# A change to a kernel

A Trainium2 kernel in Tile for eight cores. Each change is traced through the code before it is run; then its result is given, and at the end why.

## The inputs

From the reference program:

~~~python
kernel_name = 'mk_seq_preln_d1_jaxref_r8_fae5c9'
_drawn_inputs = setup_float32
def setup_float32(seed: int=0):
    np.random.seed(seed)
    _w = jnp.asarray
    def _L0_attn_setup():
        import math
        import jax, jax.numpy as jnp
        import numpy as np
        B, T, D = (2, 256, 256)
        H = 16
        HD = D // H
        key = jax.random.key(0)
        k1, k2, k3 = jax.random.split(key, 3)
        x = jax.random.normal(k1, (B, T, D), dtype=jnp.float32)
        w_attn = jax.random.normal(k2, (D, 3 * D), dtype=jnp.float32) * (1.0 / math.sqrt(D))
        w_proj = jax.random.normal(k3, (D, D), dtype=jnp.float32) * (1.0 / math.sqrt(D))
        return {'x': x, 'w_attn': w_attn, 'w_proj': w_proj}
    _L0_attn_in = _L0_attn_setup()
    def _L0_ffn_setup():
        import jax, jax.numpy as jnp
        import numpy as np
        from jax import lax
        H = 256
        I = 128
        E = 32
        K = 4
        SH_I = 256
        EPS = 1e-06
        def _rmsnorm(x, w, eps=EPS):
            var = jnp.mean(jnp.square(x.astype(jnp.float32)), axis=-1, keepdims=True)
            return (x * lax.rsqrt(var + eps)).astype(x.dtype) * w
        key = jax.random.key(0)
        ks = jax.random.split(key, 8)
        s = lambda d: 1.0 / np.sqrt(d)
        return {'x': jax.random.normal(ks[0], (2, 256, H), jnp.float32), 'norm_w': jnp.ones((H,), jnp.float32), 'router_w': jax.random.normal(ks[1], (E, H), jnp.float32) * s(H), 'w1': jax.random.normal(ks[2], (E, H, 2 * I), jnp.float32) * s(H), 'w2': jax.random.normal(ks[3], (E, I, H), jnp.float32) * s(I), 'sg': jax.random.normal(ks[4], (H, SH_I), jnp.float32) * s(H), 'su': jax.random.normal(ks[5], (H, SH_I), jnp.float32) * s(H), 'sd': jax.random.normal(ks[6], (SH_I, H), jnp.float32) * s(SH_I)}
    _L0_ffn_in = _L0_ffn_setup()
    _d = {'L0_attn_x': _L0_attn_in['x'], 'L0_attn_w_attn': _L0_attn_in['w_attn'], 'L0_attn_w_proj': _L0_attn_in['w_proj'], 'L0_ffn_norm_w': _L0_ffn_in['norm_w'], 'L0_ffn_router_w': _L0_ffn_in['router_w'], 'L0_ffn_w1': _L0_ffn_in['w1'], 'L0_ffn_w2': _L0_ffn_in['w2'], 'L0_ffn_sg': _L0_ffn_in['sg'], 'L0_ffn_su': _L0_ffn_in['su'], 'L0_ffn_sd': _L0_ffn_in['sd']}
    _x0 = _d['L0_attn_x']
    _d['L0_attn_x'] = jax.random.normal(jax.random.fold_in(jax.random.key(0), 1), (1, 1024, 256), dtype=_x0.dtype)
    del _x0
    return _d
def setup_float32(seed=0):
    import zlib
    import numpy as np
    out = dict(_drawn_inputs(seed))
    spreads = {'L0_ffn_norm_w': (1.0, 0.2)}
    factors = {}
    for name, (base, spread) in spreads.items():
        noise = np.random.default_rng([zlib.crc32(name.encode()), seed]).standard_normal(out[name].shape)
        drawn = base * np.exp(spread * noise) if base else spread * noise
        out[name] = jnp.asarray(drawn.astype(out[name].dtype))
    for name, factor in factors.items():
        out[name] = (out[name] * factor).astype(out[name].dtype)
    return out
def setup_inputs():
    return {k: jnp.asarray(v).astype(jnp.bfloat16) for k, v in setup_float32(0).items()}
~~~

## The kernel

This version passes the check below.

~~~python
from concourse import mybir
import concourse.bass as bass
ACT = mybir.ActivationFunctionType
ALU = mybir.AluOpType
BF = mybir.dt.bfloat16
F32 = mybir.dt.float32
G8 = [list(range(8))]
E = 32
def input_shard_spec():
    return {"L0_attn_x": (None, ("core_a", "core_b", "hbm"), None)}
def kernel(tc, ins, outs):
    nc = tc.nc
    x, wat, wpr = ins["L0_attn_x"], ins["L0_attn_w_attn"], ins["L0_attn_w_proj"]
    out = outs[0]
    PE, DVE, POOL, SP = mybir.EngineType.PE, mybir.EngineType.DVE, mybir.EngineType.Pool, mybir.EngineType.SP
    ACTE = mybir.EngineType.Activation
    from contextlib import ExitStack
    with ExitStack() as es:
        cst = es.enter_context(tc.sbuf_pool(name="cst", bufs=1))
        wk = es.enter_context(tc.sbuf_pool(name="wk", bufs=1))
        rot = es.enter_context(tc.sbuf_pool(name="rot", bufs=3))
        pbig = es.enter_context(tc.psum_pool(name="pbig", bufs=2))
        pms = es.enter_context(tc.psum_pool(name="pms", bufs=1))
        pacc = es.enter_context(tc.psum_pool(name="pacc", bufs=1))
        es.enter_context(tc.manual_schedule(engines={PE, DVE, POOL, ACTE, SP}))
        xs = cst.tile([128, 256], BF, name="xs")
        nc.sync.dma_start(out=xs[:], in_=x[0])
        watt = cst.tile([128, 2, 768], BF, name="watt")
        nc.scalar.dma_start(out=watt[:], in_=wat[:, :].rearrange("(k p) c -> p k c", p=128))
        rws = cst.tile([E, 256], BF, name="rws")
        nc.sync.dma_start(out=rws[:], in_=ins["L0_ffn_router_w"][:, :])
        nw = cst.tile([128, 2], BF, name="nw")
        nc.sync.dma_start(out=nw[:], in_=ins["L0_ffn_norm_w"][:].rearrange("(k p) -> p k", p=128))
        wpro = cst.tile([128, 2, 256], BF, name="wpro")
        nc.sync.dma_start(out=wpro[:], in_=wpr[:, :].rearrange("(k p) c -> p k c", p=128))
        wd = []
        def wload(o, i, after=None):
            d = nc.sync.dma_start(out=o, in_=i)
            if after is None and len(wd) >= 11:
                after = wd[-4]
            if after is not None:
                tc.add_manual_dep(d.ins, after.ins.name, mybir.DependencyInfo(
                    mybir.DependencyClass.Sync, mybir.DependencyReason.DATA), reason="pace")
            wd.append(d)
        w1 = cst.tile([128, E + 2, 2, 256], BF, name="w1")
        w2 = cst.tile([128, E + 2, 256], BF, name="w2")
        sg = ins["L0_ffn_sg"][:, :].rearrange("(k p) (s c) -> p s k c", p=128, s=2)
        su = ins["L0_ffn_su"][:, :].rearrange("(k p) (s c) -> p s k c", p=128, s=2)
        for s in range(2):
            wload(w1[:, s, :, 0:128], sg[:, s])
            wload(w1[:, s, :, 128:256], su[:, s])
        w1v = ins["L0_ffn_w1"][:, :, :].rearrange("e (k p) c -> p e k c", p=128)
        w2v = ins["L0_ffn_w2"][:, :, :].rearrange("e p c -> p e c")
        wload(w1[:, 2:4], w1v[:, 0:2])
        wload(w2[:, 0:2, :], ins["L0_ffn_sd"][:, :].rearrange("(s p) c -> p s c", p=128))
        wload(w1[:, 4:6], w1v[:, 2:4])
        wsrc = cst.tile([128, 512], BF, name="wsrc")
        nc.vector.memset(wsrc[:], 0.0)
        wps = pacc.tile([128, 512], F32, name="wps", tag="macc")
        def warm_pe(n):
            for _ in range(n):
                nc.tensor.matmul(wps[:], wsrc[:, 0:128], wsrc[:], start=True, stop=True)
        warm_pe(8)
        ident = cst.tile([128, 128], BF, name="ident")
        nc.gpsimd.memset(ident[:], 0.0)
        nc.gpsimd.affine_select(out=ident[:], in_=ident[:], pattern=[[-1, 128]], compare_op=ALU.not_equal,
                                fill=1.0, base=0, channel_multiplier=1)
        mhalf = cst.tile([128, 1], F32, name="mhalf")
        nc.gpsimd.memset(mhalf[:], -0.5)
        cmask = cst.tile([128, 128], BF, name="cmask")
        nc.gpsimd.memset(cmask[:], 3e38)
        nc.gpsimd.affine_select(out=cmask[:], in_=cmask[:], pattern=[[1, 128]], compare_op=ALU.is_ge,
                                fill=0.0, base=0, channel_multiplier=-1)
        vaug = wk.tile([128, 8, 2, 17], BF, name="vaug")
        nc.vector.memset(vaug[:], 1.0)
        qka = wk.tile([64, 2, 8, 128], BF, name="qka")
        nc.vector.memset(qka[0:33, 1].bitcast(F32), 1.0019378662109375)
        nc.vector.memset(qka[0:33, 0], 0.0)
        warm = cst.tile([1, 1], F32, name="warm")
        nc.scalar.activation(warm[:], mhalf[0:1, :], ACT.Exp)
        def tile_on(sl, shape, dt, name):
            return wk.tile([128] + shape, dt, name=name)[sl]
        def ln_stats(src, sl, nm, mul=1.0, eps=1e-5):
            st = tile_on(sl, [6], F32, f"st{nm}")
            nc.vector.bn_stats(st, src)
            mv = tile_on(sl, [2], F32, f"mv{nm}")
            nc.vector.bn_aggr(mv, st)
            ve = tile_on(sl, [1], F32, f"ve{nm}")
            nc.vector.tensor_scalar(ve, mv[:, 1:2], mul, eps, ALU.mult, ALU.add)
            r = tile_on(sl, [1], F32, f"r{nm}")
            nc.gpsimd.tensor_tensor(r, ve, mhalf[sl, :], ALU.pow)
            return mv, r
        mv0, r0 = ln_stats(xs[:], slice(0, 128), "0")
        chunks = [(0, 4), (4, 8)]
        xrx = wk.tile([128, 256], BF, name="xrx")
        yr = [wk.tile([128, 2, 8, 16], BF, name=f"yr{ci}") for ci in range(2)]
        oc = [wk.tile([128, qb - qa, 256], BF, name=f"oc{ci}") for ci, (qa, qb) in enumerate(chunks)]
        cc = es.enter_context(tc.collective(
            replica_groups=G8, shared_outs=[qka[:], vaug[:], xrx[:]] + [t[:] for t in yr] + [t[:] for t in oc], sems=7))
        sqk, sv, sx, sy0, sy1, so0, so1 = cc.sems
        sy, so = (sy0, sy1), (so0, so1)
        inc = cc.remote_dma_broadcast_einops(xrx[:], xs[:], remote_sem=sx, rearrange="R (S i) d -> S (R i) d",
                                             sizes=dict(S=8))
        cc.wait_inc(sx, inc, acquire=[xrx[:]])
        xn = wk.tile([128, 256], BF, name="xn")
        nc.vector.tensor_scalar(xn[:], xs[:], mv0[:, 0:1], r0[:, 0:1], ALU.subtract, ALU.mult)
        xnT = wk.tile([128, 2, 128], BF, name="xnT")
        tp = pms.tile([128, 2, 128], BF, name="tp", tag="ms")
        for k in range(2):
            nc.tensor.transpose(tp[:, k, :], xn[:, k * 128:(k + 1) * 128], ident[:])
        nc.vector.tensor_copy(xnT[:], tp[:])
        qkp = [pbig.tile([128, 2, 128], F32, name=f"qkp{g}", tag="big") for g in range(2)]
        vp = pms.tile([128, 256], F32, name="vp", tag="gb")
        for g in range(2):
            for s in range(2):
                c0 = s * 256 + g * 128
                for k in range(2):
                    nc.tensor.matmul(qkp[g][:, s, :], watt[:, k, c0:c0 + 128], xnT[:, k, :], start=k == 0, stop=k == 1)
        for k in range(2):
            nc.tensor.matmul(vp[:], xnT[:, k, :], watt[:, k, 512:768], start=k == 0, stop=k == 1)
        qk = [wk.tile([128, 2, 128], BF, name=f"qk{g}") for g in range(2)]
        nc.vector.tensor_copy(qk[0][:], qkp[0][:])
        nc.scalar.copy(qk[1][:], qkp[1][:])
        vs = wk.tile([128, 256], BF, name="vs")
        evac = nc.vector.tensor_copy(vs[:], vp[:])
        wload(w2[:, 2:4], w2v[:, 0:2], after=evac)
        wload(w2[:, 4:6], w2v[:, 2:4])
        for b in range(4, E, 2):
            wload(w1[:, 2 + b:4 + b], w1v[:, b:b + 2])
            if b % 4 == 2:
                wload(w2[:, b:b + 4], w2v[:, b - 2:b + 2])
        inc = 0
        for g in range(2):
            inc += cc.remote_dma_broadcast_einops(qka[32 * g + 1:32 * g + 17], qk[g][:], remote_sem=sqk,
                                                  rearrange="R (S p) a t -> S p a R t")
        cc.wait_inc(sqk, inc, acquire=[qka[:]])
        inc = cc.remote_dma_broadcast_einops(vaug[:, :, :, 0:16], vs[:].rearrange("t (g s d) -> t g s d", g=2, s=8),
                                             remote_sem=sv, rearrange="R t g S d -> S t R g d")
        cc.wait_inc(sv, inc, acquire=[vaug[:]])
        rwT = cst.tile([128, 2, E], BF, name="rwT")
        tpr = pms.tile([128, 2, E], BF, name="tpr", tag="ms")
        for k in range(2):
            nc.tensor.transpose(tpr[:, k, :], rws[:, k * 128:(k + 1) * 128], ident[0:E, 0:E])
        nc.vector.tensor_copy(rwT[:], tpr[:])
        yps = {}
        def scores(ci, kb):
            qa, qb = chunks[ci]
            q0 = max(qa, kb)
            N = (qb - q0) * 128
            sp = pbig.tile([128, 2, 512], F32, name="sp", tag="big")
            for h in range(2):
                r = slice(32 * h, 32 * h + 17)
                nc.tensor.matmul(sp[:, h, 0:N], qka[r, 1, kb, :], qka[r, 0, q0:qb, :], start=True, stop=True)
            pt = rot.tile([128, 2, 512], BF, name="pt", tag="pt", bufs=4)
            nc.scalar.activation(pt[:, :, 0:N], sp[:, :, 0:N], ACT.Exp, scale=0.25)
            return pt
        def mask(ci, kb, pt):
            if kb >= chunks[ci][0]:
                nc.vector.tensor_tensor(pt[:, :, 0:128], pt[:, :, 0:128],
                                        cmask[:].unsqueeze(1).broadcast_to([128, 2, 128]), ALU.min)
        def values(ci, kb, pt):
            qa, qb = chunks[ci]
            q0 = max(qa, kb)
            if kb == 0:
                yps[ci] = pacc.tile([128, qb - qa, 2, 17], F32, name=f"yps{ci}", tag="yacc")
            for qt in range(q0, qb):
                for h in range(2):
                    nc.tensor.matmul(yps[ci][:, qt - qa, h, :], pt[:, h, (qt - q0) * 128:(qt - q0 + 1) * 128],
                                     vaug[:, kb, h, :], start=kb == 0 and qt == qa and h == 0, stop=kb == qt,
                                     skip_group_check=True)
        def yout(ci):
            qa, qb = chunks[ci]
            nq = qb - qa
            rec = wk.tile([128, nq, 2, 1], F32, name=f"rec{ci}")
            nc.vector.reciprocal(rec[:], yps[ci][:, :, :, 16:17])
            y = wk.tile([128, nq, 2, 16], BF, name=f"y{ci}")
            nc.vector.tensor_tensor(y[:], yps[ci][:, :, :, 0:16], rec[:].broadcast_to([128, nq, 2, 16]), ALU.mult)
            inc = 0
            for g in range(2):
                inc += cc.remote_dma_broadcast_einops(yr[ci][16 * qa:16 * qb, g], y[:, :, g, :], remote_sem=sy[ci],
                                                      rearrange="R (S i) q d -> S (q i) R d", sizes=dict(S=8))
            cc.wait_inc(sy[ci], inc, acquire=[yr[ci][:]])
        units = [(ci, kb) for ci, (qa, qb) in enumerate(chunks) for kb in range(qb)]
        st = [dict(), dict()]
        def pre(ci):
            c = st[ci]
            qa, qb = chunks[ci]
            T = (qb - qa) * 16
            sl = slice(16 * qa, 16 * qb)
            idt = ident[sl, sl]
            yT = wk.tile([128, 2, T], BF, name=f"yT{ci}")
            tp = pms.tile([128, 2, T], BF, name="tpy", tag="ms")
            for g in range(2):
                nc.tensor.transpose(tp[:, g, :], yr[ci][sl, g], idt)
            yield "T1"
            nc.vector.tensor_copy(yT[:], tp[:])
            yield "T1c"
            pp = pms.tile([128, 256], F32, name="pp", tag="ms")[sl]
            for g in range(2):
                nc.tensor.matmul(pp, yT[:, g, :], wpro[:, g, :], start=g == 0, stop=g == 1)
            x1 = tile_on(sl, [256], F32, f"x1{ci}")
            yield "T2"
            nc.vector.tensor_tensor(x1, pp, xrx[sl], ALU.add)
            s6 = tile_on(sl, [6], F32, f"s6{ci}")
            nc.vector.bn_stats(s6, x1)
            yield "x1"
            mv = tile_on(sl, [2], F32, f"mvc{ci}")
            nc.vector.bn_aggr(mv, s6)
            ve2 = tile_on(sl, [2], F32, f"ve2{ci}")
            r2 = tile_on(sl, [2], F32, f"r2{ci}")
            nc.vector.tensor_scalar(ve2[:, 0:1], mv[:, 1:2], 1.0 + 1e-6, 1e-11, ALU.mult, ALU.add)
            nc.gpsimd.tensor_tensor(r2[:, 0:1], ve2[:, 0:1], mhalf[sl, :], ALU.pow)
            nc.vector.tensor_scalar(ve2[:, 1:2], mv[:, 1:2], 1e-5, None, ALU.add)
            nc.gpsimd.tensor_tensor(r2[:, 1:2], ve2[:, 1:2], mhalf[sl, :], ALU.pow)
            yield "stats"
            h0 = tile_on(sl, [256], BF, f"h0{ci}")
            nc.vector.tensor_scalar(h0, x1, mv[:, 0:1], r2[:, 0:1], ALU.subtract, ALU.mult)
            yield "h0"
            tph = pms.tile([128, 2, T], BF, name="tph", tag="ms")
            for k in range(2):
                nc.tensor.transpose(tph[:, k, :], h0[:, k * 128:(k + 1) * 128], idt)
            yield "T3"
            hT = c["hT"] = wk.tile([128, 2, T], BF, name=f"hT{ci}")
            nc.vector.tensor_tensor(hT[:], tph[:], nw[:].unsqueeze(2).broadcast_to([128, 2, T]), ALU.mult)
            yield "hT"
            lp = pms.tile([128, E], F32, name="lp", tag="ms")[sl]
            for k in range(2):
                nc.tensor.matmul(lp, hT[:, k, :], rwT[:, k, :], start=k == 0, stop=k == 1)
            yield "router"
            top = tile_on(sl, [8], F32, f"top{ci}")
            nc.vector.max(top, lp)
            nm = tile_on(sl, [1], F32, f"nm{ci}")
            nc.vector.tensor_scalar(nm, top[:, 0:1], -1.0, None, ALU.mult)
            ex = tile_on(sl, [E], F32, f"ex{ci}")
            nc.scalar.activation(ex, lp, ACT.Exp, bias=nm[:, 0:1])
            yield "ex"
            gs = tile_on(sl, [1], F32, f"gs{ci}")
            gm = tile_on(sl, [E], F32, f"gm{ci}")
            nc.vector.scalar_tensor_tensor(gm, lp, top[:, 3:4], ex, ALU.is_ge, ALU.mult, accum_out=gs)
            gr = tile_on(sl, [1], F32, f"gr{ci}")
            nc.vector.reciprocal(gr, gs)
            gt = tile_on(sl, [E], BF, f"gt{ci}")
            nc.vector.tensor_scalar(gt, gm, gr[:, 0:1], 0.5, ALU.mult, ALU.mult)
            yield "gt"
            tg = pms.tile([E, T], BF, name="tg", tag="ms")
            nc.tensor.transpose(tg[:], gt, idt)
            yield "T5"
            gT = c["gT"] = wk.tile([E, T], BF, name=f"gT{ci}")
            nc.vector.tensor_copy(gT[:], tg[:])
            yield "gT"
            res = c["res"] = tile_on(sl, [256], F32, f"res{ci}")
            nc.gpsimd.tensor_scalar(res, x1, mv[:, 0:1], r2[:, 1:2], ALU.subtract, ALU.mult)
            nc.gpsimd.tensor_tensor(res, res, x1, ALU.add)
            yield "res"
        GE = 8
        groups = [(0, 2)] + [(e, min(GE, E + 2 - e)) for e in range(2, E + 2, GE)]
        bufs = {}
        def moe_up(g):
            ci, gi = seq[g]
            e, n = groups[gi]
            gu = pbig.tile([128, 2, GE, 64], F32, name="gu", tag="big")
            bufs[g] = dict(gu=gu)
            for s in range(2):
                for j in range(n):
                    for k in range(2):
                        nc.tensor.matmul(gu[:, s, j, :], w1[:, e + j, k, s * 128:(s + 1) * 128], st[ci]["hT"][:, k, :],
                                         start=k == 0, stop=k == 1)
        def moe_tanh(g):
            n, b = groups[seq[g][1]][1], bufs[g]
            b["th"] = rot.tile([128, GE, 64], BF, name="th", tag="th")
            nc.scalar.activation(b["th"][:, 0:n], b["gu"][:, 0, 0:n], ACT.Tanh, scale=0.5)
            b["u"] = rot.tile([128, GE, 64], BF, name="u", tag="u")
            nc.scalar.copy(b["u"][:, 0:n], b["gu"][:, 1, 0:n])
        def moe_silu(g):
            n, b = groups[seq[g][1]][1], bufs[g]
            b["a"] = rot.tile([128, GE, 64], BF, name="a", tag="a")
            nc.vector.scalar_tensor_tensor(b["a"][:, 0:n], b["th"][:, 0:n], 1.0, b["gu"][:, 0, 0:n], ALU.add, ALU.mult)
        def moe_gates(g):
            ci, gi = seq[g]
            e, n = groups[gi]
            b = bufs[g]
            gb = b["gb"] = pms.tile([128, GE, 64], F32, name="gb", tag="gb")
            for j in range(n):
                nc.tensor.matmul(gb[:, j, :], ident[0:E, e - 2 + j:e - 1 + j].broadcast_to([E, 128]), st[ci]["gT"][:],
                                 start=True, stop=True)
        def moe_gcopy(g):
            n, b = groups[seq[g][1]][1], bufs[g]
            b["gbs"] = rot.tile([128, GE, 64], BF, name="gbs", tag="gbs")
            nc.scalar.copy(b["gbs"][:, 0:n], b["gb"][:, 0:n])
        def moe_mul(g):
            gi = seq[g][1]
            n, b = groups[gi][1], bufs[g]
            a, u = b["a"][:, 0:n], b["u"][:, 0:n]
            if gi == 0:
                nc.vector.scalar_tensor_tensor(a, a, 0.5, u, ALU.mult, ALU.mult)
            else:
                nc.vector.tensor_tensor(a, a, u, ALU.mult)
                nc.vector.tensor_tensor(a, a, b["gbs"][:, 0:n], ALU.mult)
        def moe_down(g):
            ci, gi = seq[g]
            a = bufs[g]["a"]
            c = st[ci]
            e, n = groups[gi]
            if gi == 0:
                c["yacc"] = pacc.tile([128, 2, 64], F32, name=f"yacc{ci}", tag="macc")
            for j in range(n):
                for d in range(2):
                    nc.tensor.matmul(c["yacc"][:, d, :], w2[:, e + j, d * 128:(d + 1) * 128], a[:, j, :],
                                     start=e + j == 0 and d == 0, stop=e + j == E + 1, skip_group_check=True)
        def fin(ci):
            c = st[ci]
            qa, qb = chunks[ci]
            nq = qb - qa
            T = nq * 16
            sl = slice(16 * qa, 16 * qb)
            yT2 = wk.tile([128, 2, T], BF, name=f"yT2{ci}")
            nc.vector.tensor_copy(yT2[:], c["yacc"][:])
            tpo = pms.tile([128, 256], BF, name="tpo", tag="ms")[sl]
            for d in range(2):
                nc.tensor.transpose(tpo[:, d * 128:(d + 1) * 128], yT2[:, d, :], ident[:])
            o = tile_on(sl, [256], BF, f"o{ci}")
            nc.vector.tensor_tensor(o, tpo, c["res"], ALU.add)
            inc = cc.remote_dma_broadcast_einops(oc[ci][:], o, remote_sem=so[ci],
                                                 repeat="R (q i) d -> S (R i) q d", sizes=dict(q=nq))
            cc.wait_inc(so[ci], inc, acquire=[oc[ci][:]])
            nc.sync.dma_start(out=out[0, qa * 128:qb * 128, :].rearrange("(q p) d -> p q d", p=128), in_=oc[ci][:])
        ng = len(groups)
        seq = [(ci, gi) for ci in range(2) for gi in range(ng)]
        moe_ops = dict(u=moe_up, t=moe_tanh, s=moe_silu, g=moe_gates, c=moe_gcopy, m=moe_mul, d=moe_down)
        pts = {}
        preA = pre(0)
        preB = pre(1)
        def run(words):
            for w in words.split():
                if w[0] in "SMV" and w[1] in "AB" and w[2:].isdigit():
                    u = ("AB".index(w[1]), int(w[2:]))
                    if w[0] == "S":
                        pts[u] = scores(*u)
                    elif w[0] == "M":
                        mask(*u, pts[u])
                    else:
                        values(*u, pts.pop(u))
                elif w == "yA":
                    yout(0)
                elif w == "yB":
                    yout(1)
                elif w[:2] in ("a:", "b:"):
                    got = next(preA if w[0] == "a" else preB)
                    assert got == w[2:], (got, w)
                elif w[:2] == "fi":
                    fin("AB".index(w[3]))
                elif w[:1] in moe_ops and w[1:].isdigit():
                    moe_ops[w[:1]](int(w[1:]))
                else:
                    assert w[:4] == "warm", w
                    warm_pe(int(w[4:]))
        run("""SA0 SA1 MA0 MA1 SA2 VA0 MA2 SA3 VA1 MA3 SB0 VA2 VA3 yA SB1 SB2 VB0 SB3 VB1 a:T1 a:T1c SB4 a:T2 VB2 a:x1
               SB5 VB3 a:stats MB4 SB6 VB4 MB5 SB7 VB5 MB6 VB6 a:h0 a:T3 MB7 a:hT VB7 a:router u0 yB a:ex t0 u1 t1
               s0 a:gt m0 a:T5 a:gT g1 c1 s1 a:res m1 u2 t2 s2 b:T1 b:T1c d0 g2 c2 m2 b:T2 b:x1
               u3 t3 d1 s3 b:stats g3 c3 m3 b:h0 u4 t4 d2 b:T3 b:hT s4 g4 c4 b:router b:ex m4 b:gt
               d3 u5 t5 s5 m5 b:T5 b:gT u6 t6 s6 d4 finA g6 c6 m6 b:res
               u7 t7 s7 d5 g7 c7 m7 u8 t8 s8 d6 g8 c8 m8 u9 t9 s9 d7 g9 c9 m9 d8 d9
               finB""")
~~~

## The check

Each version is built for the chip and then run in the instruction-level simulator with its race detector on. The run must end, and the outputs must be finite and agree with the reference within bounds. A version can fail by a data race, a semaphore race, a deadlock, NaN or inf, wrong values, a read of memory that it has not written, or a refusal by the build. The simulator fills memory that was never written with NaN and refuses most reads of bytes that still belong to an earlier tile. Tile gives a tile its slot at its first write; tiles of one tag take their slots in the order in which the code first writes them, while other ready work may be reordered; a deadlock over slots is found when the kernel is built. The race detector takes semaphore waits and drains, with what follows from them, as order. Queue order serves between TensorE's matmuls and transposes, except in the row-tile case below; on another engine it does not order a compute instruction's write after an earlier compute instruction's read, whatever the distance. It also counts as data races, when nothing orders them, two engines on one PSUM bank and 32-partition quadrant, reads included; two matmuls from different row tiles of one tiling mode into one bank and quadrant; and two Pool instructions in which different Q7 cores both read or both write the same 16 partitions, the cores being counted from each operand's start partition. A wait on an engine's compute instruction covers its earlier compute instructions. Most reads of SBUF or PSUM bytes last written under another tensor's name are refused, padding included.

## Change 1, to the kernel above

~~~diff
--- before.py
+++ after.py
@@ -71,6 +71,12 @@
         nc.gpsimd.memset(cmask[:], 3e38)
         nc.gpsimd.affine_select(out=cmask[:], in_=cmask[:], pattern=[[1, 128]], compare_op=ALU.is_ge,
                                 fill=0.0, base=0, channel_multiplier=-1)
+        hsel = cst.tile([128, 8], BF, name="hsel")
+        nc.gpsimd.memset(hsel[:], 1.0)
+        nc.gpsimd.affine_select(out=hsel[:], in_=hsel[:], pattern=[[-16, 8]], compare_op=ALU.is_ge,
+                                fill=0.0, base=0, channel_multiplier=1)
+        nc.gpsimd.affine_select(out=hsel[:], in_=hsel[:], pattern=[[16, 8]], compare_op=ALU.is_ge,
+                                fill=0.0, base=15, channel_multiplier=-1)
         vaug = wk.tile([128, 8, 2, 17], BF, name="vaug")
         nc.vector.memset(vaug[:], 1.0)
         qka = wk.tile([64, 2, 8, 128], BF, name="qka")
@@ -93,11 +99,12 @@
         mv0, r0 = ln_stats(xs[:], slice(0, 128), "0")
         chunks = [(0, 4), (4, 8)]
         xrx = wk.tile([128, 256], BF, name="xrx")
+        nrx = wk.tile([128, 8], BF, name="nrx")
         yr = [wk.tile([128, 2, 8, 16], BF, name=f"yr{ci}") for ci in range(2)]
         oc = [wk.tile([128, qb - qa, 256], BF, name=f"oc{ci}") for ci, (qa, qb) in enumerate(chunks)]
         cc = es.enter_context(tc.collective(
-            replica_groups=G8, shared_outs=[qka[:], vaug[:], xrx[:]] + [t[:] for t in yr] + [t[:] for t in oc], sems=7))
-        sqk, sv, sx, sy0, sy1, so0, so1 = cc.sems
+            replica_groups=G8, shared_outs=[qka[:], vaug[:], xrx[:], nrx[:]] + [t[:] for t in yr] + [t[:] for t in oc], sems=8))
+        sqk, sv, sx, sy0, sy1, so0, so1, sf = cc.sems
         sy, so = (sy0, sy1), (so0, so1)
         inc = cc.remote_dma_broadcast_einops(xrx[:], xs[:], remote_sem=sx, rearrange="R (S i) d -> S (R i) d",
                                              sizes=dict(S=8))
@@ -137,49 +144,128 @@
         inc = cc.remote_dma_broadcast_einops(vaug[:, :, :, 0:16], vs[:].rearrange("t (g s d) -> t g s d", g=2, s=8),
                                              remote_sem=sv, rearrange="R t g S d -> S t R g d")
         cc.wait_inc(sv, inc, acquire=[vaug[:]])
+        nps = pms.tile([128, 2, 2, 8], F32, name="nps", tag="ms")
+        sq = wk.tile([128, 2, 2, 128], BF, name="sq")
+        for g in range(2):
+            nc.vector.tensor_tensor(sq[:, g], qk[g][:], qk[g][:], ALU.mult)
+            for a in range(2):
+                nc.tensor.matmul(nps[:, g, a, :], sq[:, g, a, :], hsel[:], start=True, stop=True)
+        nmax = wk.tile([128, 1], BF, name="nmax")
+        nc.vector.tensor_reduce(nmax[:], nps[:], mybir.AxisListType.XYZ, ALU.max)
+        inc = cc.remote_dma_broadcast_einops(nrx[:].rearrange("p (r f) -> p r f", f=1), nmax[:], remote_sem=sf,
+                                             repeat="R p f -> S p R f")
+        cc.wait_inc(sf, inc, acquire=[nrx[:]])
         rwT = cst.tile([128, 2, E], BF, name="rwT")
         tpr = pms.tile([128, 2, E], BF, name="tpr", tag="ms")
         for k in range(2):
             nc.tensor.transpose(tpr[:, k, :], rws[:, k * 128:(k + 1) * 128], ident[0:E, 0:E])
         nc.vector.tensor_copy(rwT[:], tpr[:])
         yps = {}
+        sps, allpt, ran, exped, masked, summed = {}, {}, [], set(), set(), set()
         def scores(ci, kb):
+            u = (ci, kb)
             qa, qb = chunks[ci]
             q0 = max(qa, kb)
             N = (qb - q0) * 128
-            sp = pbig.tile([128, 2, 512], F32, name="sp", tag="big")
+            sp = sps[u] = pbig.tile([128, 2, 512], F32, name="sp", tag="big")
             for h in range(2):
                 r = slice(32 * h, 32 * h + 17)
                 nc.tensor.matmul(sp[:, h, 0:N], qka[r, 1, kb, :], qka[r, 0, q0:qb, :], start=True, stop=True)
-            pt = rot.tile([128, 2, 512], BF, name="pt", tag="pt", bufs=4)
-            nc.scalar.activation(pt[:, :, 0:N], sp[:, :, 0:N], ACT.Exp, scale=0.25)
-            return pt
-        def mask(ci, kb, pt):
+            ran.append(u)
+        def exps(ci, kb):
+            u = (ci, kb)
+            qa, qb = chunks[ci]
+            N = (qb - max(qa, kb)) * 128
+            if u not in allpt:
+                allpt[u] = rot.tile([128, 2, 512], BF, name="pt", tag="pt", bufs=8)
+            nc.scalar.activation(allpt[u][:, :, 0:N], sps[u][:, :, 0:N], ACT.Exp, scale=0.25)
+            exped.add(u)
+        def mask(ci, kb):
+            u = (ci, kb)
             if kb >= chunks[ci][0]:
-                nc.vector.tensor_tensor(pt[:, :, 0:128], pt[:, :, 0:128],
+                nc.vector.tensor_tensor(allpt[u][:, :, 0:128], allpt[u][:, :, 0:128],
                                         cmask[:].unsqueeze(1).broadcast_to([128, 2, 128]), ALU.min)
-        def values(ci, kb, pt):
+            masked.add(u)
+        def values(ci, kb):
+            u = (ci, kb)
             qa, qb = chunks[ci]
             q0 = max(qa, kb)
-            if kb == 0:
+            if ci not in yps:
                 yps[ci] = pacc.tile([128, qb - qa, 2, 17], F32, name=f"yps{ci}", tag="yacc")
             for qt in range(q0, qb):
                 for h in range(2):
-                    nc.tensor.matmul(yps[ci][:, qt - qa, h, :], pt[:, h, (qt - q0) * 128:(qt - q0 + 1) * 128],
+                    nc.tensor.matmul(yps[ci][:, qt - qa, h, :], allpt[u][:, h, (qt - q0) * 128:(qt - q0 + 1) * 128],
                                      vaug[:, kb, h, :], start=kb == 0 and qt == qa and h == 0, stop=kb == qt,
                                      skip_group_check=True)
+            summed.add(u)
+        ys = {}
         def yout(ci):
             qa, qb = chunks[ci]
             nq = qb - qa
             rec = wk.tile([128, nq, 2, 1], F32, name=f"rec{ci}")
             nc.vector.reciprocal(rec[:], yps[ci][:, :, :, 16:17])
-            y = wk.tile([128, nq, 2, 16], BF, name=f"y{ci}")
+            y = ys[ci] = wk.tile([128, nq, 2, 16], BF, name=f"y{ci}")
             nc.vector.tensor_tensor(y[:], yps[ci][:, :, :, 0:16], rec[:].broadcast_to([128, nq, 2, 16]), ALU.mult)
+        def ysend(ci):
+            qa, qb = chunks[ci]
+            y = ys[ci]
             inc = 0
             for g in range(2):
                 inc += cc.remote_dma_broadcast_einops(yr[ci][16 * qa:16 * qb, g], y[:, :, g, :], remote_sem=sy[ci],
                                                       rearrange="R (S i) q d -> S (q i) R d", sizes=dict(S=8))
             cc.wait_inc(sy[ci], inc, acquire=[yr[ci][:]])
+        def guard(step):
+            if step == 3:
+                red = gd["red"] = wk.tile([128, 1], BF, name="red")
+                nc.vector.tensor_reduce(red[:], nrx[:], mybir.AxisListType.X, ALU.max)
+            elif step == 4:
+                rps = gd["rps"] = pms.tile([1, 128], F32, name="rps", tag="ms")
+                nc.tensor.matmul(rps[:], gd["red"][:], ident[:], start=True, stop=True)
+            elif step == 5:
+                m1 = wk.tile([1, 1], F32, name="m1")
+                nc.vector.tensor_reduce(m1[:], gd["rps"][:], mybir.AxisListType.X, ALU.max)
+                fl = gd["fl"] = wk.tile([1, 1], mybir.dt.int32, name="fl")
+                nc.vector.tensor_scalar(fl[:], m1[:], 280.0, None, ALU.is_gt)
+            elif step == 6:
+                gd["rv"] = nc.values_load(gd["fl"][:], engines=[PE, DVE, POOL, ACTE])
+            else:
+                with tc.If(gd["rv"] > 0):
+                    shift()
+                    for u in list(ran):
+                        scores(*u)
+                        exps(*u)
+                        mask(*u)
+                        if u in summed:
+                            values(*u)
+        def shift():
+            qmask = wk.tile([128, 128], F32, name="qmask")
+            nc.gpsimd.memset(qmask[:], 3e38)
+            nc.gpsimd.affine_select(out=qmask[:], in_=qmask[:], pattern=[[-1, 128]], compare_op=ALU.is_ge,
+                                    fill=-1e30, base=0, channel_multiplier=1)
+            mx = wk.tile([128, 16], F32, name="mx")
+            for h in range(2):
+                r = slice(32 * h, 32 * h + 17)
+                for qt in range(8):
+                    sp = pbig.tile([128, 2, 512], F32, name="sp", tag="big")
+                    n = qt + 1
+                    for b in range(0, n, 4):
+                        w = min(4, n - b)
+                        nc.tensor.matmul(sp[:, b // 4, 0:w * 128], qka[r, 0, qt, :], qka[r, 1, b:b + w, :],
+                                         start=True, stop=True)
+                    d = sp[:, qt // 4, (qt % 4) * 128:(qt % 4 + 1) * 128]
+                    nc.vector.tensor_tensor(d, d, qmask[:], ALU.min)
+                    nc.vector.tensor_reduce(mx[:, 8 * h + qt:8 * h + qt + 1], sp[:].rearrange("p a b -> p (a b)")[:, 0:n * 128],
+                                            mybir.AxisListType.X, ALU.max)
+            nmx = wk.tile([128, 16], BF, name="nmx")
+            nc.vector.tensor_scalar(nmx[:], mx[:], -1.0, None, ALU.mult)
+            for h in range(2):
+                sp = pbig.tile([128, 2, 512], F32, name="sp", tag="big")
+                for qt in range(8):
+                    nc.tensor.matmul(sp[32 * h:32 * h + 1, qt // 4, (qt % 4) * 128:(qt % 4 + 1) * 128],
+                                     nmx[:, 8 * h + qt:8 * h + qt + 1], ident[:], start=True, stop=True)
+                nc.vector.tensor_copy(qka[32 * h:32 * h + 1, 0, :, :],
+                                      sp[32 * h:32 * h + 1].rearrange("p a (b t) -> p (a b) t", t=128))
+        gd = {}
         units = [(ci, kb) for ci, (qa, qb) in enumerate(chunks) for kb in range(qb)]
         st = [dict(), dict()]
         def pre(ci):
@@ -201,18 +287,18 @@
             x1 = tile_on(sl, [256], F32, f"x1{ci}")
             yield "T2"
             nc.vector.tensor_tensor(x1, pp, xrx[sl], ALU.add)
+            yield "x1"
             s6 = tile_on(sl, [6], F32, f"s6{ci}")
             nc.vector.bn_stats(s6, x1)
-            yield "x1"
+            yield "bn"
             mv = tile_on(sl, [2], F32, f"mvc{ci}")
             nc.vector.bn_aggr(mv, s6)
             ve2 = tile_on(sl, [2], F32, f"ve2{ci}")
             r2 = tile_on(sl, [2], F32, f"r2{ci}")
             nc.vector.tensor_scalar(ve2[:, 0:1], mv[:, 1:2], 1.0 + 1e-6, 1e-11, ALU.mult, ALU.add)
+            yield "ag"
             nc.gpsimd.tensor_tensor(r2[:, 0:1], ve2[:, 0:1], mhalf[sl, :], ALU.pow)
-            nc.vector.tensor_scalar(ve2[:, 1:2], mv[:, 1:2], 1e-5, None, ALU.add)
-            nc.gpsimd.tensor_tensor(r2[:, 1:2], ve2[:, 1:2], mhalf[sl, :], ALU.pow)
-            yield "stats"
+            yield "pw"
             h0 = tile_on(sl, [256], BF, f"h0{ci}")
             nc.vector.tensor_scalar(h0, x1, mv[:, 0:1], r2[:, 0:1], ALU.subtract, ALU.mult)
             yield "h0"
@@ -226,11 +312,12 @@
             lp = pms.tile([128, E], F32, name="lp", tag="ms")[sl]
             for k in range(2):
                 nc.tensor.matmul(lp, hT[:, k, :], rwT[:, k, :], start=k == 0, stop=k == 1)
-            yield "router"
+            yield "rt"
             top = tile_on(sl, [8], F32, f"top{ci}")
             nc.vector.max(top, lp)
             nm = tile_on(sl, [1], F32, f"nm{ci}")
             nc.vector.tensor_scalar(nm, top[:, 0:1], -1.0, None, ALU.mult)
+            yield "tp"
             ex = tile_on(sl, [E], F32, f"ex{ci}")
             nc.scalar.activation(ex, lp, ACT.Exp, bias=nm[:, 0:1])
             yield "ex"
@@ -248,10 +335,12 @@
             gT = c["gT"] = wk.tile([E, T], BF, name=f"gT{ci}")
             nc.vector.tensor_copy(gT[:], tg[:])
             yield "gT"
+            nc.gpsimd.tensor_scalar(ve2[:, 1:2], mv[:, 1:2], 1e-5, None, ALU.add)
+            nc.gpsimd.tensor_tensor(r2[:, 1:2], ve2[:, 1:2], mhalf[sl, :], ALU.pow)
             res = c["res"] = tile_on(sl, [256], F32, f"res{ci}")
             nc.gpsimd.tensor_scalar(res, x1, mv[:, 0:1], r2[:, 1:2], ALU.subtract, ALU.mult)
             nc.gpsimd.tensor_tensor(res, res, x1, ALU.add)
-            yield "res"
+            yield "rs"
         GE = 8
         groups = [(0, 2)] + [(e, min(GE, E + 2 - e)) for e in range(2, E + 2, GE)]
         bufs = {}
@@ -269,6 +358,8 @@
             n, b = groups[seq[g][1]][1], bufs[g]
             b["th"] = rot.tile([128, GE, 64], BF, name="th", tag="th")
             nc.scalar.activation(b["th"][:, 0:n], b["gu"][:, 0, 0:n], ACT.Tanh, scale=0.5)
+        def moe_u(g):
+            n, b = groups[seq[g][1]][1], bufs[g]
             b["u"] = rot.tile([128, GE, 64], BF, name="u", tag="u")
             nc.scalar.copy(b["u"][:, 0:n], b["gu"][:, 1, 0:n])
         def moe_silu(g):
@@ -295,7 +386,10 @@
                 nc.vector.scalar_tensor_tensor(a, a, 0.5, u, ALU.mult, ALU.mult)
             else:
                 nc.vector.tensor_tensor(a, a, u, ALU.mult)
-                nc.vector.tensor_tensor(a, a, b["gbs"][:, 0:n], ALU.mult)
+        def moe_gmul(g):
+            n, b = groups[seq[g][1]][1], bufs[g]
+            a = b["a"][:, 0:n]
+            nc.vector.tensor_tensor(a, a, b["gbs"][:, 0:n], ALU.mult)
         def moe_down(g):
             ci, gi = seq[g]
             a = bufs[g]["a"]
@@ -315,49 +409,45 @@
             sl = slice(16 * qa, 16 * qb)
             yT2 = wk.tile([128, 2, T], BF, name=f"yT2{ci}")
             nc.vector.tensor_copy(yT2[:], c["yacc"][:])
+            yield "f1"
             tpo = pms.tile([128, 256], BF, name="tpo", tag="ms")[sl]
             for d in range(2):
                 nc.tensor.transpose(tpo[:, d * 128:(d + 1) * 128], yT2[:, d, :], ident[:])
+            yield "f2"
             o = tile_on(sl, [256], BF, f"o{ci}")
             nc.vector.tensor_tensor(o, tpo, c["res"], ALU.add)
+            yield "f3"
             inc = cc.remote_dma_broadcast_einops(oc[ci][:], o, remote_sem=so[ci],
                                                  repeat="R (q i) d -> S (R i) q d", sizes=dict(q=nq))
             cc.wait_inc(so[ci], inc, acquire=[oc[ci][:]])
             nc.sync.dma_start(out=out[0, qa * 128:qb * 128, :].rearrange("(q p) d -> p q d", p=128), in_=oc[ci][:])
+            yield "f4"
         ng = len(groups)
         seq = [(ci, gi) for ci in range(2) for gi in range(ng)]
-        moe_ops = dict(u=moe_up, t=moe_tanh, s=moe_silu, g=moe_gates, c=moe_gcopy, m=moe_mul, d=moe_down)
-        pts = {}
-        preA = pre(0)
-        preB = pre(1)
+        unit_ops = dict(S=scores, E=exps, M=mask, V=values)
+        chunk_ops = dict(n=yout, x=ysend)
+        moe_ops = dict(u=moe_up, t=moe_tanh, v=moe_u, s=moe_silu, g=moe_gates, c=moe_gcopy, m=moe_mul, q=moe_gmul,
+                       d=moe_down)
+        chains = {"a": pre(0), "b": pre(1), "A": fin(0), "B": fin(1)}
         def run(words):
             for w in words.split():
-                if w[0] in "SMV" and w[1] in "AB" and w[2:].isdigit():
-                    u = ("AB".index(w[1]), int(w[2:]))
-                    if w[0] == "S":
-                        pts[u] = scores(*u)
-                    elif w[0] == "M":
-                        mask(*u, pts[u])
-                    else:
-                        values(*u, pts.pop(u))
-                elif w == "yA":
-                    yout(0)
-                elif w == "yB":
-                    yout(1)
-                elif w[:2] in ("a:", "b:"):
-                    got = next(preA if w[0] == "a" else preB)
+                if ":" in w:
+                    got = next(chains[w[0]])
                     assert got == w[2:], (got, w)
-                elif w[:2] == "fi":
-                    fin("AB".index(w[3]))
-                elif w[:1] in moe_ops and w[1:].isdigit():
-                    moe_ops[w[:1]](int(w[1:]))
+                elif w[0] == "G":
+                    guard(int(w[1:]))
+                elif w[0] == "W":
+                    warm_pe(int(w[1:]))
+                elif w[0] in unit_ops:
+                    unit_ops[w[0]]("AB".index(w[1]), int(w[2:]))
+                elif w[0] in chunk_ops:
+                    chunk_ops[w[0]]("AB".index(w[1]))
                 else:
-                    assert w[:4] == "warm", w
-                    warm_pe(int(w[4:]))
-        run("""SA0 SA1 MA0 MA1 SA2 VA0 MA2 SA3 VA1 MA3 SB0 VA2 VA3 yA SB1 SB2 VB0 SB3 VB1 a:T1 a:T1c SB4 a:T2 VB2 a:x1
-               SB5 VB3 a:stats MB4 SB6 VB4 MB5 SB7 VB5 MB6 VB6 a:h0 a:T3 MB7 a:hT VB7 a:router u0 yB a:ex t0 u1 t1
-               s0 a:gt m0 a:T5 a:gT g1 c1 s1 a:res m1 u2 t2 s2 b:T1 b:T1c d0 g2 c2 m2 b:T2 b:x1
-               u3 t3 d1 s3 b:stats g3 c3 m3 b:h0 u4 t4 d2 b:T3 b:hT s4 g4 c4 b:router b:ex m4 b:gt
-               d3 u5 t5 s5 m5 b:T5 b:gT u6 t6 s6 d4 finA g6 c6 m6 b:res
-               u7 t7 s7 d5 g7 c7 m7 u8 t8 s8 d6 g8 c8 m8 u9 t9 s9 d7 g9 c9 m9 d8 d9
-               finB""")
+                    moe_ops[w[0]](int(w[1:]))
+        run("""SA0 SA1 EA0 G3 G4 EA1 SA2 MA0 G5 G6 VA0 EA2 SA3 MA1 VA1 EA3 MA2 SB0 MA3 SB1 EB0 VA2 VA3 G7 nA EB1
+               SB2 xA VB0 EB2 SB3 VB1 EB3 SB4 a:T1 VB2 a:T1c EB4 SB5 a:T2 VB3 EB5 MB4 SB6 a:x1 VB4 EB6 SB7 MB5 a:bn
+               VB5 EB7 MB6 MB7 VB6 a:ag VB7 nB a:pw xB a:h0 a:T3 a:hT u0 u1 t0 v0 s0 m0 b:T1 u2 t1 b:T1c v1 s1 m1
+               b:T2 t2 u3 b:x1 v2 s2 b:bn m2 a:rt d0 t3 b:ag a:tp v3 u4 b:pw s3 a:ex b:h0 t4 a:gt v4 s4 b:T3 b:hT
+               m3 u5 m4 u6 t5 v5 s5 m5 a:T5 u7 t6 a:gT a:rs v6 s6 g1 m6 t7 b:rt u8 b:tp c1 s7 b:ex g2 t8 q1 u9 b:gt
+               c2 v7 q2 g3 d1 s8 c3 d2 t9 q3 g4 v8 m7 b:T5 d3 b:gT s9 c4 b:rs v9 g6 q4 m8 d4 c6 m9 g7 q6 A:f1 c7 d5
+               d6 q7 g8 d7 c8 A:f2 g9 q8 A:f3 d8 c9 A:f4 q9 d9 B:f1 B:f2 B:f3 B:f4""")
~~~

### Trace

1. The diff, in order.
   - Hunk 1 adds `hsel` [128, 8], built on Pool.
   - Hunk 2 adds `nrx` [128, 8], a shared output, and an eighth semaphore `sf`.
   - Hunk 3 adds `nps` (PSUM tag "ms"), `sq`, `nmax` and a broadcast on `sf`. It splits `scores` from `exps`, gives tag "pt" 8 slots, and adds `sps`, `allpt`, `guard` and `shift` (tags "ms" and "big", one `tc.If`). It also splits `yout` and `ysend`.
   - The `pre` hunks move yields and put the second `ve2` operation on Pool.
   - The MoE hunks split `moe_u` off `moe_tanh` and `moe_gmul` off `moe_mul`.
   - The last hunk makes `fin` a generator and replaces the `run` order.

2. PSUM space. Tag "big" holds 2 slots of 128 × 4 KiB, which is 4 banks. "ms", "gb", "macc" and "yacc" take one bank each, so 8 in all, the number the Trainium skill gives in its PSUM page. `nps` is 2·2·8·4 = 128 bytes per partition and `rps` is 512 bytes; both fit one bank.

3. Norm path. Does `nps` mix groups? Each of the four matmuls has `start=True, stop=True` on its own 8 columns, and none accumulates later, so clearing bits costs nothing. `hsel` keeps p − 16j ≥ 0 and 15 + 16j − p ≥ 0, so column j selects rows 16j to 16j+15. `nmax` is written in full, then sent; `nrx` is acquired after `cc.wait_inc(sf, ...)`. `sems=8` matches eight unpacked names. This closes.

4. Guard flag. `fl` is 1 when the largest squared head norm exceeds 280. The q and k entries are near unit variance, over 16 dimensions, so the maximum lies well under 280. The branch is therefore expected not to be taken.

5. Generator labels. `pre` now yields T1, T1c, T2, x1, bn, ag, pw, h0, T3, hT, rt, tp, ex, gt, T5, gT, rs. The words for a: and b: follow that order, and so do f1 to f4. Every assertion holds.

6. Tag "ms", one slot. The order is `tp`, `nps`, `tpr`, `rps` (G4, read by G5), a:T1/T1c, a:T2/x1, a:T3/hT, b:T1/T1c, b:T2/x1, a:rt (last read a:gt), b:T3/hT, a:T5/gT, b:rt (last read b:gt), b:T5/gT, A:f2/f3, B:f2/f3. Each last read is written before the next first write. No cycle here.

7. Tag "gb", one slot. The words run g1 c1 g2 c2 g3 c3 g4 c4 g6 c6 g7 c7 g8 c8 g9 c9, alternating all the way. Tag "macc": `yacc1` is first written by d5, after A:f1 reads `yacc0`. Both close.

8. Tag "big" in the MoE part. u9 takes the slot of u7, whose reader v7 is written after u9. Is that a cycle? u9 sits on PE and v7 on ScalarE. Before v7 on ScalarE stand t8 and c2, needing u8 and g2, both ahead of u9 on PE. u9 merely waits, so this one is not a cycle.

9. Tag "big" at G7. `ran` then holds SA0–SA3, SB0 and SB1. Inside the If, `scores(*u)` rebinds `sps[u]` for SB1, and EB1 after the If reads that new tile, whose only writer is in the untaken branch. Do the bytes carry that name? Whichever of the two slots the new tile, 16 + 2 + 6 = 24 tiles later, lands on, its bytes are under an earlier tile's ownership. That is a possible refused read at run time.

10. Rotating SBUF tags. `rot` has `bufs=3`, and no hunk touches that line. "th": t3 needs s0, t4 needs s1, and t9 needs s6; each comes earlier. "u": v3 needs m0, v4 needs m1, v7 needs m4, v9 needs m6; each comes earlier. "gbs": c4 needs q1, c6 needs q2, c7 needs q3, and all come earlier. These close.

11. Tag "a": `b["a"] = rot.tile([128, GE, 64], BF, name="a", tag="a")` has no own `bufs`, so 3 slots. It is first written in `moe_silu` and last read in `moe_down`.
    - s0, s1 and s2 take slots 0, 1 and 2.
    - s3 needs d0, which is written before it ("a:rt d0 t3 ... s3").
    - s4 needs a slot back from d1 or d2. In the words, s4 stands at "a:gt v4 s4 b:T3 b:hT", while the first later release is "q2 g3 d1 s8".

    In the old order d1 preceded s3, so three slots sufficed.

12. Can d1 run while s4 waits? d1 reads `a` of group 1 after q1, which is `nc.vector.tensor_tensor(a, a, b["gbs"]...)`. q1 needs c1, c1 needs g1, and g1 reads `gT`, written by a:gT with `nc.vector.tensor_copy(gT[:], tg[:])`. Both a:gT and q1 are VectorE instructions written after s4. The kernel enters `tc.manual_schedule(engines={PE, DVE, ...})`, which names DVE, so VectorE holds the written order. The Trainium skill's tensor-engine page says VectorE's queue is strict FIFO. So s4 waits for d1, d1 for q1, and q1 stands behind s4.

13. Could another release open the slot? a0 went to a3. a2 is freed by d2, which needs q2, also behind s4. a3 is freed by d3, later still. Even running a:gT early would leave a5 to a7 (s5, s6, s7) wanting slots before d1. At s7, eight `a` tiles have been requested and only d0 is written. The cycle does not depend on timing.

14. Weighing. The tag "a" cycle is certain and is found while slots are assigned, when the kernel is built. The step 9 read could arise only in a run, so it comes later. The forecast is a deadlock over slots, at s4.

Verdict before the run: it deadlocks (chance of passing: 4 in 100).

### Result

The version deadlocked.

~~~text
concourse.bass_interp.DeadlockException: Deadlock detected!
Tile a_812 (needed by I-813, InstTensorScalarPtr from kernel.py::368) is waiting for a slot of tag 'a' (without tag= or offset=, a tile's tag is its name) of pool 'rot' (bufs=3); all of that tag's slots are held by a_690, a_735, a_795.
If the tiles on a line above must be live at the same time, raise bufs= for their tag or give some of them another tag.
Core 0, ins I-818, InstTensorTensor from kernel.py::310 deadlocked waiting for instruction I-813, InstTensorScalarPtr from kernel.py::368 to start in instruction I-818
Core 0, ins I-819, InstTensorTensor from kernel.py::388 deadlocked waiting for instruction I-818, InstTensorTensor from kernel.py::310 to start in instruction I-819
Core 0, ins I-821, InstMatmult from kernel.py::355 deadlocked waiting for instruction I-818, InstTensorTensor from kernel.py::310 to complete in instruction I-821
Core 0, ins I-822, InstMatmult from kernel.py::355 deadlocked waiting for instruction I-818, InstTensorTensor from kernel.py::310 to complete in instruction I-822
Core 0, ins I-822, InstMatmult from kernel.py::355 deadlocked waiting for instruction I-821, InstMatmult from kernel.py::355 to start in instruction I-822
Core 0, ins I-823, InstMatmult from kernel.py::355 deadlocked waiting for instruction I-822, InstMatmult from kernel.py::355 to start in instruction I-823
Core 0, ins I-824, InstMatmult from kernel.py::355 deadlocked waiting for instruction I-823, InstMat
~~~

## Trying a fix

Steps 11 to 13 found it: a_812, needed by I-813, is s4's tile, while a_690, a_735 and a_795 wait for d1 to d3. Seven must live at s7, so tag "a" needs 7. Step 9's read is also real: EB1 must precede G7.

~~~diff
--- before.py
+++ after.py
@@ -365,5 +365,5 @@
         def moe_silu(g):
             n, b = groups[seq[g][1]][1], bufs[g]
-            b["a"] = rot.tile([128, GE, 64], BF, name="a", tag="a")
+            b["a"] = rot.tile([128, GE, 64], BF, name="a", tag="a", bufs=7)
             nc.vector.scalar_tensor_tensor(b["a"][:, 0:n], b["th"][:, 0:n], 1.0, b["gu"][:, 0, 0:n], ALU.add, ALU.mult)
         def moe_gates(g):
@@ -445,5 +445,5 @@
                 else:
                     moe_ops[w[0]](int(w[1:]))
-        run("""SA0 SA1 EA0 G3 G4 EA1 SA2 MA0 G5 G6 VA0 EA2 SA3 MA1 VA1 EA3 MA2 SB0 MA3 SB1 EB0 VA2 VA3 G7 nA EB1
+        run("""SA0 SA1 EA0 G3 G4 EA1 SA2 MA0 G5 G6 VA0 EA2 SA3 MA1 VA1 EA3 MA2 SB0 MA3 SB1 EB0 VA2 VA3 EB1 G7 nA
                SB2 xA VB0 EB2 SB3 VB1 EB3 SB4 a:T1 VB2 a:T1c EB4 SB5 a:T2 VB3 EB5 MB4 SB6 a:x1 VB4 EB6 SB7 MB5 a:bn
                VB5 EB7 MB6 MB7 VB6 a:ag VB7 nB a:pw xB a:h0 a:T3 a:hT u0 u1 t0 v0 s0 m0 b:T1 u2 t1 b:T1c v1 s1 m1
~~~

With 7 slots, s7 takes the slot freed by d0, s8 that of d1 and s9 that of d2, each written earlier. Four more tiles of 1 KiB per partition fit SBUF. With EB1 before G7, every "sp" tile made in the If is read only there, and allpt already holds all six units. The broadcast on sf and the flag load have not yet been run; they are the main remaining risk. Chance of passing: 77 in 100.

The patched version passed the check.

The run confirms that the version with both hunks has no deadlock over slots. By the code `bufs=7` removes it, since EB1's place touches no slot of tag "a"; the patched version was not run on a chip. Neither hunk was tested alone. "Step 9's read is also real" goes beyond the runs: none reached that read. The fault is cured with no added order among the MoE words; it costs 4 KiB per partition, and EB1's place behind G7. Keeping three slots would instead need each `moe_down` and its producers moved: d1 ahead of s4, d2 ahead of s5, and so on to d6 ahead of s9.

## Why change 1 failed

A slot returns after its tile's last reader, and the listed order holds; the rule is in the code and the message. Before the change, each `moe_down` stood early enough in the words for three slots. The second hazard, which no run reached, has its own rule: a tile whose only writer is in a branch not taken has no bytes written under its own name to read after it.

The build stops while the instructions are being ordered, so no program exists and nothing reaches a chip.

The trace in hindsight. The forecast was right. Steps 11 and 12 decided it, and both hold, as does step 13's count of eight `a` tiles requested by s7 with only d0 written. The read by EB1 in step 9 was not reached by the failing run, so whether it would be refused stays open; the patched version still rebinds `sps` for SB1 but lacks that read, because EB1 now precedes G7. Step 4 rests on an estimate of the input spread, and these results do not settle it.

To carry over. When a change reorders a hand-written schedule, take each rotating tag, list first writes and last reads in the new order, and check that the release a write waits for does not depend, directly or through other engines, on that write or on work held behind it.
